# A change to a kernel

A Trainium2 kernel in raw Bass. Each change is traced through the code before it is run; then its result is given, and at the end why.

## The inputs

From the reference program:

~~~python
kernel_name = 'mk_xattn_ffn_d1_seqx_r8_0f091e'
~~~

The reference program's inputs, by name, type and shape:

~~~text
x: float32 [2, 512, 128]
ctx_1024: float32 [2, 77, 128]
mask_Bx1xSxS2_ik1: int32 [2, 1, 512, 77]
L0_xattn_Wv: float32 [8, 8]
L0_xattn_Wk: float32 [8, 8]
L0_xattn_Wq: float32 [8, 8]
L0_xattn_Wo: float32 [128, 128]
L0_xattn_bo: float32 [128]
L0_ffn_router_w: float32 [8, 128]
L0_ffn_w_fc: float32 [8, 512, 128]
L0_ffn_w_proj: float32 [8, 128, 512]
L0_ffn_shared_fc: float32 [512, 128]
L0_ffn_shared_proj: float32 [128, 512]
~~~

## The kernel

This version passes the check below. Parts that the changes do not touch are left out, as marked.

~~~python
from contextlib import ExitStack
import concourse.bass as bass
from concourse import mybir
F32 = mybir.dt.float32
F32R = mybir.dt.float32r
BF16 = mybir.dt.bfloat16
I32 = mybir.dt.int32
U32 = mybir.dt.uint32
ALU = mybir.AluOpType
ACT = mybir.ActivationFunctionType
AX_X = mybir.AxisListType.X
P = 128
B, S, D = 2, 512, 128
NT = B * S // P
TB = S // P
H, HD = 16, 8
SK = 77
SKP = 80
UH = H // 2
JH = 4
NU = NT * 2
UPB = TB * 2
CH = UH * SKP // P
NE = 8
NN = NE + 1
FF = 512
FT = FF // P
TOPK = 2
QLAG = 4
VH = UH * HD
VS = VH + UH
VT_AT = 1
RG = P // JH
PNR = 4
WARM = 9
EPS = 1e-5
MASKED = -1e20
SCALE = 1.0 / float(D) ** 0.5
SMALL = 3 * HD
NDYN = (TOPK * S) // P - 1
TPH = NE + NDYN
NTILE = B * TPH
ROW = D + 4
ID, WT = D, D + 1
SKIP = 4095
GROUP = 4
GPH = -(-TPH // GROUP)
NG = B * GPH
HSLOTS = 8
RSLOTS = 4
YSLOTS = 3 * NT
SET_AFTER = (3, 6)
FIRST_ADDED = 26
XSLOTS = 20
UPBANKS = 3
def xattn_moe(nc, x, ctx_t, mask, small, wo_r, bo, w_all, out):
    ctx = ExitStack()
    with ctx:
        def sb(name, shape, dt):
            return ctx.enter_context(nc.sbuf_tensor(name, shape, dt))
        def sem(name):
            return ctx.enter_context(nc.semaphore(name))
        slots_dram = nc.dram_tensor("slots_dram", (NTILE * P, ROW), F32).ap()
        y_dram = nc.dram_tensor("y_dram", (TOPK * B * S, D), F32).ap()
# ... lines 65 to 98 left out
        SOFT = NDYN * 2 * FF - 2 * UH * SK - 2 * CH * P
        s_sub = p_area[:, SOFT:SOFT + 2 * UH * SK].rearrange("p (i h k) -> p i h k", i=2, h=UH)
        prob_t = p_area[:, SOFT + 2 * UH * SK:].rearrange("p (i c q) -> p i c q", i=2, c=CH)
        FREE_SPARE = SOFT // (2 * FF)
# ... lines 103 to 111 left out
        xn2_t = sb("xn2_t", [P, B, S], F32)
        rows = sb("rows", [P, NT, TOPK, ROW], F32)
        empty = sb("empty", [P, ROW], F32)
        ints = sb("ints", [P, 64], I32)
# ... lines 116 to 119 left out
        before = sb("before", [P, NE, NE], F32)
        below0 = sb("below0", [P, NE, NE], F32)
        shift_first = sb("shift_first", [P, NE], F32)
        moved_first = sb("moved_first", [P, TB, NE], F32)
        slot_first = sb("slot_first", [P, NE, TOPK, TB], F32)
        upper = sb("upper", [P, P], BF16)
        ones = sb("ones", [P, P], BF16)
        top = sb("top", [P, B, TB, NE], F32)
        top_at = sb("top_at", [P, B, TB, NE], U32)
        gap = sb("gap", [P, B, TB], F32)
        gap_exp = sb("gap_exp", [P, B, TB], F32)
        w_den = sb("w_den", [P, B, TB], F32)
        sel = sb("sel", [P, B, TOPK, TB, NE], BF16)
        sel_sum = sb("sel_sum", [P, B, NE], BF16)
        first_slot = sb("first_slot", [P, B, TOPK, TB], F32)
        over = sb("over", [P, NE, NE - 1], F32)
        extra = sb("extra", [P, B, NE], F32)
# ... lines 137 to 140 left out
        slot_e = sb("slot_e", [P, TB, NE], F32)
        slot_sel = sb("slot_sel", [P, TOPK, TB, NE], F32)
        slot_f = sb("slot_f", [P, TOPK, TB], F32)
        slot = sb("slot", [P, B, TOPK, TB], U32)
        tile_end = sb("tile_end", [1, NE], F32)
        tile_cmp = sb("tile_cmp", [1, NDYN, NE - 1], F32)
# ... lines 147 to 149 left out
        xg = g_area[:, :].rearrange("p (i c) -> p i c", c=ROW)
        y_in = [g_area[:, b * TPH * ROW:b * TPH * ROW + TOPK * TB * D].rearrange("p (k t d) -> p k t d", k=TOPK, d=D)
                for b in range(B)]
        hid = sb("hid", [P, HSLOTS, S], F32)
        upper_f = hid[:, 0, 0:P]
        ps = ctx.enter_context(nc.psum_tensor("ps", [P, 8, 512], F32))
        PROB_BANK, KQ_BANK = 4, 5
        PV_BANK, MISC_BANK = 6, 7
        X_BANK = (6, 7, 4, 5)
        V_BANK = 2
        UP_BANK = (0, 1, 2)
        Y_BANK = (3, 4)
        XT_BANK = (5, 6)
        SHARED_BANK = (3, 5)
# ... lines 164 to 189 left out
        at_done, at_read, proj_done, x2_done, var2_ready, rstd2_ready = (sem(n) for n in (
            "at_done", "at_read", "proj_done", "x2_done", "var2_ready", "rstd2_ready"))
        xn2_done, xt2_done, xn2_read, top_read = (sem(n) for n in (
            "xn2_done", "xt2_done", "xn2_read", "top_read"))
        empty_ready, table_ready = sem("empty_ready"), sem("table_ready")
        logit_done, gap_done, gap_exp_done, sel_done, sel_sum_done = (sem(n) for n in (
# ... lines 196 to 203 left out
        def at_least(eng, s, n):
            if n > 0:
                eng.wait_ge(s, n)
        def heads_of(bank):
            return ps[:, bank, 0:JH * SK].rearrange("p (j k) -> p j k", k=SK)
        def weights_of(i):
            j = i % TPH
            return w[:, 1 + j, :] if j < NE else w_spare[:, j - NE, :]
        def tiles_of(g):
            b, q = g // GPH, g % GPH
            return range(b * TPH + q * GROUP, b * TPH + min(TPH, (q + 1) * GROUP))
        def group_of(i):
            j = i % TPH
            return i // TPH * GPH + j // GROUP, j % GROUP == 1
        def block_of(i):
            return FT + i
        LAST_BLOCKS = FT + NTILE
        def downs(u):
            if u < FT:
                return 1
            return u - FT + 2 if u < LAST_BLOCKS else NTILE + 2
        def rank_ps():
            return ps[:, MISC_BANK, 64:64 + (TB + 1) * NE].rearrange("p (t e) -> p t e", e=NE)
        def rows_of(a):
            return a.rearrange("(b p t) d -> p b t d", b=B, p=P)
        def load_y(eng, b, k):
            eng.wait_ge(y_out[b], 16 * TPH)
            rows_k = rows_of(y_dram[k * B * S:(k + 1) * B * S, :])
            eng.dma_start(y_in[b][:, k, :, :], rows_k[:, b, :, :]).then_inc(y_in_done[b], 16)
        block = ctx.enter_context(nc.Block())
        @block.sync
        def _(sp):
# ... lines 236 to 254 left out
            for b in range(B):
                sp.wait_ge(slots_done[b], 16 * TOPK * TB)
                for g in range(b * GPH, (b + 1) * GPH):
                    i = tiles_of(g)
                    sp.dma_start(xg[:, i[0]:i[-1] + 1, :], slots_v[:, i[0]:i[-1] + 1, :]).then_inc(xg_in[g], 16)
                sp.wait_ge(net_done, b + 1)
                for j in range(NDYN):
                    i = b * TPH + NE + j
                    if j == FREE_SPARE:
                        sp.wait_ge(pv_done, NU)
                    if b > 0:
                        sp.wait_ge(down_done, downs(block_of(i - TPH)))
                    if j >= 2:
                        sp.wait_ge(extra_in[j - 2], 16 * (b + 1))
                    n = sp.value_load(tile_net[0:1, b, j:j + 1], min_val=0, max_val=NE - 1)
                    sp.dma_start(weights_of(i), w_all[bass.ds(n + 1, 1), :, :].rearrange("n p c -> p (n c)"))\
                      .then_inc(extra_in[j], 16)
            out_v = rows_of(out)
            for k in range(TOPK):
                load_y(sp, 0, k)
            sp.wait_ge(total_done, 1)
            sp.dma_start(out_v[:, 0, :, :], x2[:, 0:TB, :]).then_inc(out_done, 16)
            load_y(sp, 1, 0)
            sp.wait_ge(total_done, 2)
            sp.dma_start(out_v[:, 1, 0:TB // 2, :], x2[:, TB:TB + TB // 2, :]).then_inc(out_done, 16)
            sp.wait_ge(out_done, 16 * 3)
        @block.gpsimd
        def _(pool):
            steps = [0]
            def link(ins):
                steps[0] += 1
                ins.then_inc(pool_step, 1)
                pool.wait_ge(pool_step, steps[0])
            link(pool.memset(head_mask[:, :], 1.0))
            link(pool.affine_select(out=head_mask[:, :], in_=head_mask[:, :], compare_op=ALU.is_ge, fill=0.0,
                                    base=0, pattern=[[-HD, H]], channel_multiplier=1))
            pool.affine_select(out=head_mask[:, :], in_=head_mask[:, :], compare_op=ALU.is_ge, fill=0.0,
                               base=HD - 1, pattern=[[HD, H]], channel_multiplier=-1).then_inc(head_ready, 1)
            link(pool.memset(ident[:, :], 0.0))
            pool.affine_select(out=ident[:, :], in_=ident[:, :], compare_op=ALU.not_equal, fill=1.0,
                               base=0, pattern=[[-1, P]], channel_multiplier=1).then_inc(ident_ready, 1)
            link(pool.memset(minus_half[:, :], -0.5))
            def root_inverse(i, which, g):
                pool.wait_ge(var_ready, i + 1)
                pool.tensor_tensor(rstd[:, which, g * TB:(g + 1) * TB], var_eps[:, which, g * TB:(g + 1) * TB],
                                   minus_half[:, :], ALU.pow).then_inc(rstd_ready, 1)
            def root_inverse2(q):
                pool.wait_ge(var2_ready, q + 1)
                pool.tensor_tensor(rstd[:, 1, q:q + 1], var_eps[:, 1, q:q + 1], minus_half[:, 0:1], ALU.pow)\
                    .then_inc(rstd2_ready, 1)
            def mask_to_bias(first, last):
                pool.wait_ge(mask_in[first // TB], 16)
                pool.tensor_scalar(mask_bias[:, first:last, :], mask_sb[:, first:last, :],
                                   0.0, MASKED, ALU.is_equal, ALU.mult).then_inc(bias_ready, 1)
            pool.wait_ge(ident_ready, 1)
            pool.tensor_copy(ident_bf[:, :], ident[:, :]).then_inc(ident_ready, 1)
            pool.memset(empty[:, :], 0.0).then_inc(pool_step, 1)
            steps[0] += 1
            pool.wait_ge(pool_step, steps[0])
            pool.memset(empty[:, ID:ID + 1].bitcast(I32), SKIP).then_inc(empty_ready, 1)
            root_inverse(0, 0, 0)
            mask_to_bias(0, 1)
            mask_to_bias(1, TB)
            pool.memset(vblk_t[:, :, :, SK:SKP], 0.0).then_inc(const_ready, 1)
            pool.memset(prob_n[:, :, :, SK:SKP], 0.0).then_inc(const_ready, 1)
            link(pool.memset(head_rows[:, :, :], 1.0))
            link(pool.affine_select(out=head_rows[:, :, :], in_=head_rows[:, :, :], compare_op=ALU.is_ge, fill=0.0,
                                    base=0, pattern=[[P, CH], [-SKP, UH]], channel_multiplier=1))
            link(pool.affine_select(out=head_rows[:, :, :], in_=head_rows[:, :, :], compare_op=ALU.is_ge, fill=0.0,
                                    base=SKP - 1, pattern=[[-P, CH], [SKP, UH]], channel_multiplier=-1))
            def add_bias(b):
                pool.wait_ge(bo_in, 16)
                pool.wait_ge(x_in[b], 16)
                tiles = slice(b * TB, (b + 1) * TB)
                pool.tensor_tensor(x_bo[:, tiles, :], x_sb[:, tiles, :],
                                   bo_sb[:, :].unsqueeze(1).broadcast_to([P, TB, D]), ALU.add)\
                    .then_inc(xbo_ready, 1)
            def v_blocks(b):
                pool.wait_ge(v_read, 1)
                pool.wait_ge(hmask_ready, 2)
                pool.tensor_tensor(vblk_t[:, b, :, 0:SK], v_t[:, b, :].unsqueeze(1).broadcast_to([P, UH, SK]),
                                   half_mask[:, :].unsqueeze(2).broadcast_to([P, UH, SK]),
                                   ALU.mult).then_inc(vblk_t_ready, 1)
            def tables():
                pool.iota(ints[:, 0:16], pattern=[[B * S, TOPK], [S, B], [1, TB]], base=0, channel_multiplier=TB)
                pool.iota(ints[:, 16:24], pattern=[[1, NE]], base=0, channel_multiplier=0)
                pool.iota(ints[:, 24:31], pattern=[[P, NE - 1]], base=P, channel_multiplier=0)
                pool.iota(ints[:, 32:40], pattern=[[-P, NE]], base=(NE - 1) * P, channel_multiplier=0)
                link(pool.iota(ints[:, 40:40 + NDYN], pattern=[[1, NDYN]], base=0, channel_multiplier=0))
                for k in range(TOPK):
                    pool.tensor_copy(rows[:, :, k, ID:ID + 1].rearrange("p t c -> p (t c)").bitcast(I32),
                                     ints[:, NT * k:NT * (k + 1)])
                pool.tensor_copy(iota_e[:, :], ints[:, 16:24])
                pool.tensor_copy(thresholds[:, :], ints[:, 24:31])
                pool.tensor_copy(k_extra[:, :], ints[:, 32:40])
                pool.tensor_copy(iota_tile[:, :], ints[:, 40:40 + NDYN])
                pool.memset(ones[:, :], 1.0)
                pool.memset(rows[:, :, :, WT + 1:ROW], 0.0)
                pool.memset(upper_f, 1.0)
                link(pool.memset(before[:, :, :], 1.0))
                pool.affine_select(out=before[:, :, :], in_=before[:, :, :], compare_op=ALU.is_ge, fill=0.0,
                                   base=-1, pattern=[[1, NE], [-1, NE]], channel_multiplier=0)
                link(pool.affine_select(out=upper_f, in_=upper_f, compare_op=ALU.is_ge, fill=0.0,
                                        base=-1, pattern=[[1, P]], channel_multiplier=-1))
                pool.tensor_copy(upper[:, :], upper_f).then_inc(table_ready, 1)
            v_blocks(0)
            v_blocks(1)
            for b in range(B):
                pool.tensor_copy(v_ones[:, b * CH:(b + 1) * CH, :, VH:VS],
                                 head_rows[:, :, :].unsqueeze(2).broadcast_to([P, CH, 2, UH])).then_inc(vones_ready, 1)
            root_inverse(1, 0, 1)
            mask_to_bias(TB, NT)
            add_bias(0)
            add_bias(1)
            tables()
            for q in range(TB):
                root_inverse2(q)
            def assign():
                link(pool.tensor_scalar(first_slot[:, 0, :, :], top_at[:, 0, :, 0:TOPK].rearrange("p t k -> p k t"),
                                        float(P), 0.0, ALU.mult, ALU.add))
                pool.wait_ge(extra_done, 1)
                link(pool.tensor_tensor(below0[:, :, :], before[:, :, :].rearrange("p e f -> p f e"),
                                        extra[:, 0, :].unsqueeze(2).broadcast_to([P, NE, NE]), ALU.mult))
                link(pool.tensor_tensor(below0[:, 0:4, :], below0[:, 0:4, :], below0[:, 4:8, :], ALU.add))
                link(pool.tensor_tensor(below0[:, 0:2, :], below0[:, 0:2, :], below0[:, 2:4, :], ALU.add))
                pool.tensor_tensor(base_tile[:, 0, :], below0[:, 0, :], below0[:, 1, :], ALU.add).then_inc(base_ready, 1)
                pool.wait_ge(base_ready, 1)
                link(pool.tensor_scalar(shift_first[:, :], base_tile[:, 0, :], float(P), None, ALU.mult))
                link(pool.tensor_tensor(shift_first[:, :], shift_first[:, :], k_extra[:, :], ALU.add))
                link(pool.tensor_scalar(moved_first[:, :, :], rank_sb[:, 0:TB, :], float(P), None, ALU.is_ge))
                link(pool.tensor_tensor(moved_first[:, :, :], moved_first[:, :, :],
                                        shift_first[:, :].unsqueeze(1).broadcast_to([P, TB, NE]), ALU.mult))
                link(pool.tensor_tensor(moved_first[:, :, :], moved_first[:, :, :], rank_sb[:, 0:TB, :], ALU.add))
                at = slot_first
                link(pool.tensor_tensor(at[:, :, :, :].rearrange("p e k t -> p k t e"), sel[:, 0, :, :, :],
                                        moved_first[:, :, :].unsqueeze(1).broadcast_to([P, TOPK, TB, NE]), ALU.mult))
                link(pool.tensor_tensor(at[:, 0:4, :, :], at[:, 0:4, :, :], at[:, 4:8, :, :], ALU.add))
                link(pool.tensor_tensor(at[:, 0:2, :, :], at[:, 0:2, :, :], at[:, 2:4, :, :], ALU.add))
                link(pool.tensor_tensor(at[:, 0, :, :], at[:, 0, :, :], at[:, 1, :, :], ALU.add))
                link(pool.tensor_tensor(at[:, 2, :, :], at[:, 0, :, :], first_slot[:, 0, :, :], ALU.add))
                pool.tensor_copy(slot[:, 0, :, :], at[:, 2, :, :]).then_inc(slot_done, 1)
            root_inverse2(TB)
            assign()
            def send_rows(b, first, last):
                pool.wait_ge(slots_set[b], 16)
                pool.wait_ge(weight_done, b + 1)
                pool.wait_ge(slot_done, b + 1)
                pool.wait_ge(copy_done, TB * (b + 1))
                for i in range(first, last):
                    k, t = i // TB, i % TB
                    pool.indirect_dma_start(
                        out=slots_dram, out_offset=bass.IndirectOffsetOnAxis(ap=slot[:, b, k, t:t + 1], axis=0),
                        in_=rows[:, b * TB + t, k, :], in_offset=None).then_inc(slots_done[b], 16)
            for q in range(TB + 1, NT):
                send_rows(0, 2 * (q - TB - 1), 2 * (q - TB))
                root_inverse2(q)
            send_rows(0, 2 * TB - 2, TOPK * TB)
            send_rows(1, 0, TOPK * TB)
            for i in range(NTILE):
                pool.wait_ge(y_read, i + 1)
                pool.indirect_dma_start(
                    out=y_dram, out_offset=bass.IndirectOffsetOnAxis(ap=xg[:, i, ID:ID + 1].bitcast(U32), axis=0),
                    in_=y_sb[:, i % YSLOTS, :], in_offset=None, bounds_check=TOPK * B * S - 1, oob_is_err=False)\
                    .then_inc(y_out[i // TPH], 16)
        @block.scalar
        def _(act):
            act.dma_start(small_sb[:, :],
                          bass.AP(tensor=small.tensor, offset=0, ap=[[0, H], [SMALL, HD], [1, SMALL]]))\
                .then_inc(small_in, 16)
            act.wait_ge(kv_done, 1)
            act.activation(k_t[:, :], ps[:, PROB_BANK, 0:B * SK], ACT.Copy).then_inc(k_read, 1)
            act.activation(v_t[:, :, :].rearrange("p b k -> p (b k)"), ps[:, V_BANK, 0:B * SK], ACT.Copy)\
                .then_inc(v_read, 1)
            for t in range(TB):
                act.wait_ge(xt_done, t + 1)
                act.activation(xn_t[:, 0, t * P:(t + 1) * P], ps[:, X_BANK[t], 0:P], ACT.Copy).then_inc(xn_read, 1)
            def exps(k):
                act.wait_ge(sub_done, k + 1)
                at_least(act, pt_done, k - PNR + 1)
                if k == 0:
                    act.wait_ge(const_ready, 2)
                act.activation(prob_n[:, k % PNR, :, 0:SK], s_sub[:, k % 2, :, :], ACT.Exp, scale=SCALE)\
                    .then_inc(exp_done, 1)
            def read_transposed(k):
                act.wait_ge(pt_done, k + 1)
                at_least(act, pv_done, k - 1)
                act.activation(prob_t[:, k % 2, :, :].rearrange("p c q -> p (c q)"),
                               ps[:, PROB_BANK:PROB_BANK + 2, :].rearrange("p i s -> p (i s)")[:, 0:CH * P],
                               ACT.Copy).then_inc(pt_read, 1)
            def read_attn(q):
                act.wait_ge(at_done, q + 1)
                act.activation(attn_t[:, :], ps[:, MISC_BANK, 0:P], ACT.Copy).then_inc(at_read, 1)
            def read_xn2(q):
                act.wait_ge(xt2_done, q + 1)
                act.activation(xn2_t[:, q // TB, q % TB * P:(q % TB + 1) * P], ps[:, MISC_BANK, 0:P], ACT.Copy)\
                    .then_inc(xn2_read, 1)
            def gap_exps(b):
                act.wait_ge(gap_done, b + 1)
                act.activation(gap_exp[:, b, :], gap[:, b, :], ACT.Exp).then_inc(gap_exp_done, 1)
            def copy_rows(q):
                act.wait_ge(xn2_done, q + 1)
                act.activation(rows[:, q, 1, 0:D], rows[:, q, 0, 0:D], ACT.Copy).then_inc(copy_done, 1)
            for k in range(NU + 1):
                q = (k - QLAG) // 2
                if VT_AT <= k < VT_AT + 3:
                    c = 4 * (k - VT_AT)
                    n = min(4, B * CH - c)
                    act.wait_ge(vt_done, k - VT_AT + 1)
                    act.activation(v_ones[:, c:c + n, :, 0:VH],
                                   ps[:, MISC_BANK, 0:n * P].rearrange("p (c i v) -> p c i v", i=2, v=VH), ACT.Copy)\
                        .then_inc(vblk_ready, 1)
                if k >= QLAG and k % 2 == 0:
                    if k == QLAG:
                        act.wait_ge(xt_done, NT)
                        act.activation(xn_t[:, 1, :], ps[:, MISC_BANK, :], ACT.Copy).then_inc(xn_read, 1)
                    if k < NU:
                        read_attn(q)
                if k > QLAG and k % 2 == 1:
                    read_xn2(q)
                if k >= 1:
                    read_transposed(k - 1)
                if k < NU:
                    exps(k)
                if k > QLAG and k % 2 == 1:
                    copy_rows(q)
                if k == TB * 2 + QLAG:
                    gap_exps(0)
            def relu(u):
                act.wait_ge(up_done, u + 1)
                at_least(act, square_done, u - RSLOTS + 1)
                act.activation(r[:, u % RSLOTS, :], ps[:, UP_BANK[u % UPBANKS], :], ACT.Relu).then_inc(relu_done, 1)
            def read_group(g):
                i = tiles_of(g)
                act.wait_ge(xgt_done, g + 1)
                at = i[0] % TPH
                act.activation(xg_t[:, at:at + len(i), :],
                               ps[:, XT_BANK[g % 2], 0:len(i) * P].rearrange("p (i q) -> p i q", q=P),
                               ACT.Copy).then_inc(xgt_read, 1)
            def weigh(i):
                act.wait_ge(down_done, downs(block_of(i)))
                if i == YSLOTS:
                    act.wait_ge(y_out[0], 16 * TPH)
                act.activation(y_sb[:, i % YSLOTS, :], ps[:, Y_BANK[i % 2], 0:D], ACT.Copy,
                               scale=xg[:, i, WT:WT + 1]).then_inc(y_read, 1)
            read_attn(NT - 2)
            relu(0)
            read_xn2(NT - 2)
            copy_rows(NT - 2)
            relu(1)
            read_attn(NT - 1)
            relu(2)
            relu(3)
            read_xn2(NT - 1)
            copy_rows(NT - 1)
            gap_exps(1)
            read_group(0)
            for i in range(NTILE):
                relu(block_of(i))
                g, second = group_of(i)
                if second and g + 1 < NG:
                    read_group(g + 1)
                if i >= 2:
                    weigh(i - 2)
            weigh(NTILE - 2)
            weigh(NTILE - 1)
            for u in range(LAST_BLOCKS, LAST_BLOCKS + FT):
                relu(u)
            load_y(act, 1, 1)
            act.wait_ge(total_done, 3)
            act.dma_start(rows_of(out)[:, 1, TB // 2:TB, :], x2[:, TB + TB // 2:NT, :]).then_inc(out_done, 16)
        @block.vector
        def _(dve):
            steps = [0]
            def step(ins):
                steps[0] += 1
                ins.then_inc(dve_step, 1)
            def link(ins):
                step(ins)
                dve.wait_ge(dve_step, steps[0])
            def layer_norm_stats(which, src, g):
                for t in range(g * TB, (g + 1) * TB):
                    last = dve.bn_stats(stats[:, which, t, :], src[:, t, :])
                link(last)
                for t in range(g * TB, (g + 1) * TB):
                    last = dve.bn_aggr(mv[:, which, t, :], stats[:, which, t, :])
                link(last)
                dve.tensor_scalar(var_eps[:, which, g * TB:(g + 1) * TB], mv[:, which, g * TB:(g + 1) * TB, 1],
                                  EPS, None, ALU.add).then_inc(var_ready, 1)
            def layer_norm_apply(i, which, src, dst, g):
                dve.wait_ge(rstd_ready, i + 1)
                for t in range(g * TB, (g + 1) * TB):
                    dve.tensor_scalar(dst[:, t, :], src[:, t, :], mv[:, which, t, 0:1],
                                      rstd[:, which, t:t + 1], ALU.subtract, ALU.mult).then_inc(xn_ready, 1)
# ... lines 548 to 561 left out
            def key_blocks(b):
                dve.wait_ge(kq_done, 1)
                dve.wait_ge(hmask_ready, 1)
                dve.tensor_tensor(kblk[:, b, :, :],
                                  ps[:, KQ_BANK, b * SK:(b + 1) * SK].unsqueeze(1).broadcast_to([P, JH, SK]),
                                  group_mask[:, :].unsqueeze(2).broadcast_to([P, JH, SK]), ALU.mult)\
                    .then_inc(kblk_ready, 1)
            key_blocks(0)
            layer_norm_apply(0, 0, x_sb, xn, 0)
            key_blocks(1)
            def scores_max(k):
                dve.wait_ge(score_done, k + 1)
                dve.tensor_reduce(s_max[:, k % 2, :].rearrange("p (g j) -> p g j", j=JH),
                                  ps[:, 2 * (k % 2):2 * (k % 2) + 2, 0:JH * SK]
                                  .rearrange("p g (j k) -> p g j k", k=SK), AX_X, ALU.max)\
                    .then_inc(max_done, 1)
            def scores_sub(k):
                dve.wait_ge(max_done, k + 1)
                at_least(dve, exp_done, k - 1)
                dve.tensor_tensor(s_sub[:, k % 2, :, :].rearrange("p (g j) k -> p g j k", j=JH),
                                  ps[:, 2 * (k % 2):2 * (k % 2) + 2, 0:JH * SK]
                                  .rearrange("p g (j k) -> p g j k", k=SK),
                                  s_max[:, k % 2, :].rearrange("p (g j) -> p g j", j=JH).unsqueeze(3)
                                  .broadcast_to([P, 2, JH, SK]), ALU.subtract).then_inc(sub_done, 1)
            def attention_out(q):
                dve.wait_ge(pv_done, 2 * q + 2)
                pv = ps[:, PV_BANK, 0:2 * VS].rearrange("p (i v) -> p i v", v=VS)
                dve.reciprocal(sum_rec[:, :, :], pv[:, :, VH:VS]).then_inc(rec_done, 1)
                at_least(dve, at_done, q)
                dve.wait_ge(rec_done, q + 1)
                dve.tensor_tensor(attn[:, :].rearrange("p (i h d) -> p i h d", i=2, d=HD),
                                  pv[:, :, 0:VH].rearrange("p i (h d) -> p i h d", d=HD),
                                  sum_rec[:, :, :].unsqueeze(3).broadcast_to([P, 2, UH, HD]), ALU.mult)\
                    .then_inc(attn_done, 1)
            def residual(q):
                dve.wait_ge(proj_done, q + 1)
                dve.wait_ge(xbo_ready, q // TB + 1)
                dve.tensor_tensor(x2[:, q, :], ps[:, MISC_BANK, 0:D], x_bo[:, q, :], ALU.add).then_inc(x2_done, 1)
                dve.wait_ge(x2_done, q + 1)
                link(dve.bn_stats(stats[:, 1, q, :], x2[:, q, :]))
                link(dve.bn_aggr(mv[:, 1, q, :], stats[:, 1, q, :]))
                dve.tensor_scalar(var_eps[:, 1, q:q + 1], mv[:, 1, q, 1:2], EPS, None, ALU.add).then_inc(var2_ready, 1)
            def norm(q):
                dve.wait_ge(rstd2_ready, q + 1)
                dve.tensor_scalar(rows[:, q, 0, 0:D], x2[:, q, :], mv[:, 1, q, 0:1], rstd[:, 1, q:q + 1],
                                  ALU.subtract, ALU.mult).then_inc(xn2_done, 1)
            def top_of(q):
                b, t = q // TB, q % TB
                dve.wait_ge(logit_done, q + 1)
                link(dve.max(top[:, b, t, :], ps[:, MISC_BANK, 0:NE]))
                dve.max_index(top_at[:, b, t, :], top[:, b, t, :], ps[:, MISC_BANK, 0:NE]).then_inc(top_read, 1)
            def route(b):
                dve.wait_ge(top_read, TB * (b + 1))
                dve.wait_ge(table_ready, 1)
                dve.tensor_tensor(sel[:, b, :, :, :],
                                  top_at[:, b, :, 0:TOPK].rearrange("p t k -> p k t").unsqueeze(3)
                                  .broadcast_to([P, TOPK, TB, NE]),
                                  iota_e[:, :].unsqueeze(1).unsqueeze(1).broadcast_to([P, TOPK, TB, NE]),
                                  ALU.is_equal).then_inc(sel_done, 1)
                dve.tensor_tensor(gap[:, b, :], top[:, b, :, 1], top[:, b, :, 0], ALU.subtract).then_inc(gap_done, 1)
                dve.wait_ge(sel_done, b + 1)
                with nc.allow_low_precision("counts of at most eight"):
                    dve.tensor_reduce(sel_sum[:, b, :], sel[:, b, :, :, :].rearrange("p k t e -> p e k t"),
                                      mybir.AxisListType.XY, ALU.add).then_inc(sel_sum_done, 1)
                if b > 0:
                    step(dve.tensor_scalar(first_slot[:, b, :, :], top_at[:, b, :, 0:TOPK].rearrange("p t k -> p k t"),
                                           float(P), float(b * TPH * P), ALU.mult, ALU.add))
            def read_ranks(b):
                dve.wait_ge(rank_done, b + 1)
                dve.tensor_copy(rank_sb[:, :, :], rank_ps()).then_inc(rank_read, 1)
                dve.wait_ge(rank_read, b + 1)
            def weigh(b):
                tiles = slice(b * TB, (b + 1) * TB)
                dve.wait_ge(gap_exp_done, b + 1)
                link(dve.tensor_scalar(w_den[:, b, :], gap_exp[:, b, :], 1.0, None, ALU.add))
                link(dve.reciprocal(rows[:, tiles, 0, WT], w_den[:, b, :]))
                dve.tensor_tensor(rows[:, tiles, 1, WT], gap_exp[:, b, :], rows[:, tiles, 0, WT], ALU.mult)\
                    .then_inc(weight_done, 1)
            def over_tiles(a):
                return a.unsqueeze(1).broadcast_to([P, TB, NE])
            def count_extra():
                link(dve.tensor_tensor(over[:, :, :], rank_sb[:, TB, :].unsqueeze(2).broadcast_to([P, NE, NE - 1]),
                                       thresholds[:, :].unsqueeze(1).broadcast_to([P, NE, NE - 1]), ALU.is_gt))
                dve.tensor_reduce(extra[:, 0, :], over[:, :, :], AX_X, ALU.add).then_inc(extra_done, 1)
            def assign(b):
                link(dve.tensor_tensor(over[:, :, :], rank_sb[:, TB, :].unsqueeze(2).broadcast_to([P, NE, NE - 1]),
                                       thresholds[:, :].unsqueeze(1).broadcast_to([P, NE, NE - 1]), ALU.is_gt))
                link(dve.tensor_reduce(extra[:, b, :], over[:, :, :], AX_X, ALU.add))
                link(dve.tensor_tensor(below[:, :, :], before[:, :, :],
                                       extra[:, b, :].unsqueeze(1).broadcast_to([P, NE, NE]), ALU.mult))
                link(dve.tensor_reduce(base_tile[:, b, :], below[:, :, :], AX_X, ALU.add))
                link(dve.scalar_tensor_tensor(shift0[:, :], base_tile[:, b, :], float(P), k_extra[:, :],
                                              ALU.mult, ALU.add))
                link(dve.scalar_tensor_tensor(moved[:, :, :], rank_sb[:, 0:TB, :], float(P), over_tiles(shift0[:, :]),
                                              ALU.is_ge, ALU.mult))
                link(dve.tensor_tensor(slot_e[:, :, :], moved[:, :, :], rank_sb[:, 0:TB, :], ALU.add))
                link(dve.tensor_tensor(slot_sel[:, :, :, :], sel[:, b, :, :, :],
                                       slot_e[:, :, :].unsqueeze(1).broadcast_to([P, TOPK, TB, NE]), ALU.mult))
                link(dve.tensor_reduce(slot_f[:, :, :], slot_sel[:, :, :, :], AX_X, ALU.add))
                dve.tensor_tensor(slot[:, b, :, :], slot_f[:, :, :], first_slot[:, b, :, :], ALU.add)\
                    .then_inc(slot_done, 1)
            def nets(b):
                if b == 0:
                    dve.wait_ge(base_ready, 1)
                link(dve.tensor_tensor(tile_end[:, :], base_tile[0:1, b, :], extra[0:1, b, :], ALU.add))
                link(dve.tensor_tensor(tile_cmp[:, :, :],
                                       tile_end[:, 0:NE - 1].unsqueeze(1).broadcast_to([1, NDYN, NE - 1]),
                                       iota_tile[0:1, :].unsqueeze(2).broadcast_to([1, NDYN, NE - 1]), ALU.is_le))
                with nc.allow_low_precision("whole numbers below eight"):
                    dve.tensor_reduce(tile_net[:, b, 0:NDYN], tile_cmp[:, :, :], AX_X, ALU.add).then_inc(net_done, 1)
            for k in range(NU):
                q = (k - QLAG) // 2
                if k >= QLAG and k % 2 == 0:
                    attention_out(q)
                scores_max(k)
                if k == TB * 2 + QLAG:
                    read_ranks(0)
                scores_sub(k)
                if k >= QLAG and k % 2 == 0:
                    residual(q)
                    norm(q)
                if k > QLAG and k % 2 == 1:
                    top_of(q)
                if k == 0:
                    dve.wait_ge(x_in[1], 16)
                    layer_norm_stats(0, x_sb, 1)
                if k == 2:
                    layer_norm_apply(1, 0, x_sb, xn, 1)
                if k == TB * 2 + QLAG - 1:
                    route(0)
                if k == TB * 2 + QLAG:
                    count_extra()
                if k == TB * 2 + QLAG + 1:
                    weigh(0)
                if k == TB * 2 + QLAG + 2:
                    nets(0)
            for q in (NT - 2, NT - 1):
                attention_out(q)
                residual(q)
                norm(q)
                if q < NT - 1:
                    top_of(q)
            def square(u):
                dve.wait_ge(relu_done, u + 1)
                if u >= HSLOTS:
                    dve.wait_ge(down_done, downs(u - HSLOTS))
                dve.tensor_tensor(hid[:, u % HSLOTS, :], r[:, u % RSLOTS, :], r[:, u % RSLOTS, :], ALU.mult)\
                    .then_inc(square_done, 1)
            def add_shared(b):
                tiles = slice(b * TB, (b + 1) * TB)
                dve.wait_ge(down_done, 1 if b == 0 else NTILE + 2)
                dve.tensor_tensor(x2[:, tiles, :], ps[:, SHARED_BANK[b], :].rearrange("p (t d) -> p t d", d=D),
                                  x2[:, tiles, :], ALU.add).then_inc(base_done, 1)
            for u in range(FT):
                square(u)
            top_of(NT - 1)
            route(1)
            weigh(1)
            add_shared(0)
            read_ranks(1)
            assign(1)
            nets(1)
            def add_terms(b, first, last):
                tiles = slice(b * TB + first, b * TB + last)
                dve.wait_ge(y_in_done[b], 16 * TOPK)
                dve.wait_ge(base_done, b + 1)
                for k in range(TOPK):
                    ins = dve.tensor_tensor(x2[:, tiles, :], x2[:, tiles, :], y_in[b][:, k, first:last, :], ALU.add)
                    if k < TOPK - 1:
                        link(ins)
                ins.then_inc(total_done, 1)
            for u in range(FT, LAST_BLOCKS + FT):
                square(u)
                if u == block_of(FIRST_ADDED):
                    add_terms(0, 0, TB)
            add_shared(1)
            add_terms(1, 0, TB // 2)
            add_terms(1, TB // 2, TB)
        @block.tensor
        def _(pe):
            pe.wait_ge(warm_ready, 1)
            def keep_warm(count):
                for _ in range(count):
                    pe.matmul(ps[:, 3, :], lhsT=warm[:, 0:P], rhs=warm[:, :], start=True, stop=True)
            keep_warm(WARM)
            pe.wait_ge(bd_ready, 3)
            pe.wait_ge(ctx_in, 16)
            def bd_of(i):
                return bd[:, i, :, :].rearrange("p h e -> p (h e)")
            pe.matmul(ps[:, PROB_BANK, 0:B * SK], lhsT=bd_of(0), rhs=ctx_sb[:, :], start=True, stop=True)
            pe.matmul(ps[:, V_BANK, 0:B * SK], lhsT=bd_of(2), rhs=ctx_sb[:, :],
                      start=True, stop=True).then_inc(kv_done, 1)
            pe.wait_ge(k_read, 1)
            pe.matmul(ps[:, KQ_BANK, 0:B * SK], lhsT=bd_of(1), rhs=k_t[:, :],
                      start=True, stop=True).then_inc(kq_done, 1)
            def transpose_x(t):
                pe.wait_ge(xn_ready, t + 1)
                if X_BANK[t] == PROB_BANK:
                    pe.wait_ge(k_read, 1)
                if X_BANK[t] == KQ_BANK:
                    pe.wait_ge(kblk_ready, B)
                pe.transpose(ps[:, X_BANK[t], 0:P], xn[:, t, :], ident[:, :]).then_inc(xt_done, 1)
            def transpose_x1():
                pe.wait_ge(vblk_ready, 3)
                for t in range(TB, NT):
                    pe.wait_ge(xn_ready, t + 1)
                    pe.transpose(ps[:, MISC_BANK, (t - TB) * P:(t - TB + 1) * P], xn[:, t, :], ident[:, :])\
                        .then_inc(xt_done, 1)
            def transpose_v(i):
                pe.wait_ge(xn_read, 2)
                at_least(pe, vblk_ready, i)
                pe.wait_ge(const_ready, 1)
                flat = vblk_t[:, :, :, :].rearrange("p b h k -> p (b h k)")
                for j in range(min(4, B * CH - 4 * i)):
                    c = 4 * i + j
                    pe.wait_ge(vblk_t_ready, c // CH + 1)
                    last = pe.transpose(ps[:, MISC_BANK, j * P:(j + 1) * P], flat[:, c * P:(c + 1) * P], ident[:, :])
                last.then_inc(vt_done, 1)
            pe.wait_ge(ident_ready, 1)
            transpose_x(0)
            keep_warm(1)
            transpose_x(1)
            pe.wait_ge(ident_ready, 2)
            def scores(k):
                b, qt, half = k // UPB, k % UPB // 2, k % 2
                if k < UPB:
                    pe.wait_ge(xn_read, qt + 1)
                    pe.wait_ge(bias_ready, 1 if k < 2 else 2)
                if k == 0:
                    pe.wait_ge(kblk_ready, 1)
                if k == 1:
                    pe.wait_ge(v_read, 1)
                if k == UPB:
                    pe.wait_ge(kblk_ready, 2)
                    pe.wait_ge(bias_ready, 3)
                    pe.wait_ge(xn_read, TB + 1)
                at_least(pe, sub_done, k - 1)
                for i in range(2):
                    pe.matmul(heads_of(2 * (k % 2) + i), lhsT=ident_bf[:, :],
                              rhs=mask_bias[:, b * TB + qt, :].unsqueeze(1).broadcast_to([P, JH, SK]),
                              start=True, stop=False)
                q = slice(qt * P, (qt + 1) * P)
                for i in range(2):
                    dims = slice((2 * half + i) * RG, (2 * half + i + 1) * RG)
                    last = pe.matmul(heads_of(2 * (k % 2) + i), lhsT=xn_t[dims, b, q], rhs=kblk[dims, b, :, :],
                                     start=False, stop=True)
                last.then_inc(score_done, 1)
            def transpose_probs(k):
                pe.wait_ge(exp_done, k + 1)
                if k == 0:
                    pe.wait_ge(xn_read, TB)
                at_least(pe, pt_read, k)
                rows_n = prob_n[:, k % PNR, :, :].rearrange("p h k -> p (h k)")
                for c in range(CH):
                    last = pe.transpose(ps[:, PROB_BANK + c // 4, c % 4 * P:(c % 4 + 1) * P],
                                        rows_n[:, c * P:(c + 1) * P], ident[:, :])
                last.then_inc(pt_done, 1)
# ... lines 819 to 831 left out
            def transpose_attn(q):
                pe.wait_ge(attn_done, q + 1)
                if q == 0:
                    pe.wait_ge(xn_read, TB + 1)
                at_least(pe, top_read, q)
                if q == TB:
                    pe.wait_ge(rank_read, 1)
                pe.transpose(ps[:, MISC_BANK, 0:P], attn[:, :], ident[:, :]).then_inc(at_done, 1)
            def project_out(q):
                pe.wait_ge(at_read, q + 1)
                if q == 0:
                    pe.wait_ge(wo_in, 16)
                pe.matmul(ps[:, MISC_BANK, 0:D], lhsT=attn_t[:, :], rhs=wo_sb[:, 0:D],
                          start=True, stop=True).then_inc(proj_done, 1)
            def transpose_xn2(q):
                pe.wait_ge(xn2_done, q + 1)
                pe.transpose(ps[:, MISC_BANK, 0:P], rows[:, q, 0, 0:D], ident[:, :]).then_inc(xt2_done, 1)
            def logits(q):
                pe.wait_ge(xn2_read, q + 1)
                pe.matmul(ps[:, MISC_BANK, 0:NE], lhsT=xn2_t[:, q // TB, q % TB * P:(q % TB + 1) * P],
                          rhs=wo_sb[:, D:D + NE], start=True, stop=True).then_inc(logit_done, 1)
            def ranks(b):
                pe.wait_ge(sel_done, b + 1)
                pe.wait_ge(top_read, TB * (b + 1))
                first = True
                for k in range(TOPK):
                    pe.matmul(rank_ps()[:, 0:TB, :], lhsT=upper[:, :], rhs=sel[:, b, k, :, :], start=first, stop=False)
                    first = False
                    for t in range(TB - 1):
                        pe.matmul(rank_ps()[:, t + 1:TB, :], lhsT=ones[:, :],
                                  rhs=sel[:, b, k, t, :].unsqueeze(1).broadcast_to([P, TB - 1 - t, NE]),
                                  start=False, stop=k == TOPK - 1 and t == TB - 2)
                pe.wait_ge(sel_sum_done, b + 1)
                last = pe.matmul(rank_ps()[:, TB, :], lhsT=ones[:, :], rhs=sel_sum[:, b, :], start=True, stop=True)
                last.then_inc(rank_done, 1)
            for k in range(NU):
                q = (k - QLAG) // 2
                scores(k)
                if k == 1:
                    transpose_x(2)
                    transpose_x(3)
                if VT_AT <= k < VT_AT + 3:
                    transpose_v(k - VT_AT)
                if k == TB * 2 + QLAG:
                    ranks(0)
                elif k >= QLAG and k % 2 == 0:
                    transpose_attn(q)
                if k > QLAG and k % 2 == 1:
                    transpose_xn2(q)
                if k >= 1:
                    transpose_probs(k - 1)
                if k == TB * 2 + QLAG:
                    transpose_attn(q)
                elif k >= QLAG and k % 2 == 0:
                    project_out(q)
                if k > QLAG and k % 2 == 1:
                    logits(q)
                if k >= 2:
                    pv(k - 2)
                if k == VT_AT + 2:
                    transpose_x1()
                if k == TB * 2 + QLAG:
                    project_out(q)
            def first_shared(b):
                return 0 if b == 0 else LAST_BLOCKS
            def up_shared(b, first, last):
                pe.wait_ge(xn2_read, TB * (b + 1))
                for f in range(first, last):
                    u = first_shared(b) + f
                    if u == 0:
                        pe.wait_ge(sub_done, NU - 1)
                        pe.wait_ge(w_in[0], 16)
                    if u == 2:
                        pe.wait_ge(sub_done, NU)
                    at_least(pe, relu_done, u - UPBANKS + 1)
                    pe.matmul(ps[:, UP_BANK[u % UPBANKS], :], lhsT=w[:, 0, f * P:(f + 1) * P], rhs=xn2_t[:, b, :],
                              start=True, stop=True).then_inc(up_done, 1)
            def down_shared(b, first, last):
                if first == 0:
                    pe.wait_ge(square_done, first_shared(b) + FT)
                    if b == 1:
                        pe.wait_ge(xgt_read, NG)
                for t in range(first, last):
                    for f in range(FT):
                        ins = pe.matmul(ps[:, SHARED_BANK[b], t * P:(t + 1) * P],
                                        lhsT=hid[:, (first_shared(b) + f) % HSLOTS, t * P:(t + 1) * P],
                                        rhs=w[:, 0, FF + f * P:FF + (f + 1) * P], start=(f == 0), stop=(f == FT - 1))
                if last == TB:
                    ins.then_inc(down_done, 1)
            def transpose_group(g):
                pe.wait_ge(xg_in[g], 16)
                at_least(pe, xgt_read, g - 1)
                if g == 0:
                    pe.wait_ge(pt_read, NU)
                if g == 1:
                    pe.wait_ge(attn_done, NT)
                for i in tiles_of(g):
                    last = pe.transpose(ps[:, XT_BANK[g % 2], i % TPH % GROUP * P:(i % TPH % GROUP + 1) * P], xg[:, i, 0:D],
                                        ident[:, :])
                last.then_inc(xgt_done, 1)
# ... lines 932 to 946 left out
            def down(i):
                u = block_of(i)
                pe.wait_ge(square_done, u + 1)
                if i == 0:
                    pe.wait_ge(base_done, 1)
                elif i > 1:
                    pe.wait_ge(y_read, i - 1)
                wt = weights_of(i)
                for f in range(FT):
                    last = pe.matmul(ps[:, Y_BANK[i % 2], 0:D], lhsT=hid[:, u % HSLOTS, f * P:(f + 1) * P],
                                     rhs=wt[:, FF + f * P:FF + (f + 1) * P], start=(f == 0), stop=(f == FT - 1))
                last.then_inc(down_done, 1)
# ... lines 959 to 989 left out
def kernel(x, ctx_1024, mask_Bx1xSxS2_ik1, L0_xattn_Wv, L0_xattn_Wk, L0_xattn_Wq, L0_xattn_Wo, L0_xattn_bo,
# ... lines 991 to 1009 left out
    for name, a in arrays.items():
        arrays[name] = a = np.ascontiguousarray(a)
        args.append(nc.dram_tensor(name, a.shape, mybir.dt.from_np(a.dtype), kind="ExternalInput").ap())
    args.append(nc.dram_tensor("out", (B * S, D), F32, kind="ExternalOutput").ap())
# ... lines 1014 to 1017 left out
~~~

## The check

Each version is built for the chip and then run in the instruction-level simulator with its race detector on. The run must end, and the outputs must be finite and agree with the reference within bounds. A version can fail by a data race, a semaphore race, a deadlock, NaN or inf, wrong values, a read of memory that it has not written, or a refusal by the build. The simulator fills memory that was never written with NaN and refuses most reads of bytes that still belong to an earlier tile.

## Change 1, to the kernel above

~~~diff
--- before.py
+++ after.py
@@ -370,6 +370,7 @@
             for q in range(TB):
                 root_inverse2(q)
             def assign():
+                pool.wait_ge(top_read, TB)
                 link(pool.tensor_scalar(first_slot[:, 0, :, :], top_at[:, 0, :, 0:TOPK].rearrange("p t k -> p k t"),
                                         float(P), 0.0, ALU.mult, ALU.add))
                 pool.wait_ge(extra_done, 1)
@@ -393,7 +394,6 @@
                 link(pool.tensor_tensor(at[:, 0, :, :], at[:, 0, :, :], at[:, 1, :, :], ALU.add))
                 link(pool.tensor_tensor(at[:, 2, :, :], at[:, 0, :, :], first_slot[:, 0, :, :], ALU.add))
                 pool.tensor_copy(slot[:, 0, :, :], at[:, 2, :, :]).then_inc(slot_done, 1)
-            root_inverse2(TB)
             assign()
             def send_rows(b, first, last):
                 pool.wait_ge(slots_set[b], 16)
@@ -405,10 +405,13 @@
                     pool.indirect_dma_start(
                         out=slots_dram, out_offset=bass.IndirectOffsetOnAxis(ap=slot[:, b, k, t:t + 1], axis=0),
                         in_=rows[:, b * TB + t, k, :], in_offset=None).then_inc(slots_done[b], 16)
-            for q in range(TB + 1, NT):
-                send_rows(0, 2 * (q - TB - 1), 2 * (q - TB))
-                root_inverse2(q)
-            send_rows(0, 2 * TB - 2, TOPK * TB)
+            root_inverse2(TB)
+            send_rows(0, 0, 3)
+            root_inverse2(TB + 1)
+            send_rows(0, 3, 6)
+            root_inverse2(TB + 2)
+            send_rows(0, 6, TOPK * TB)
+            root_inverse2(TB + 3)
             send_rows(1, 0, TOPK * TB)
             for i in range(NTILE):
                 pool.wait_ge(y_read, i + 1)
@@ -676,6 +679,7 @@
                 scores_max(k)
                 if k == TB * 2 + QLAG:
                     read_ranks(0)
+                    count_extra()
                 scores_sub(k)
                 if k >= QLAG and k % 2 == 0:
                     residual(q)
@@ -689,8 +693,6 @@
                     layer_norm_apply(1, 0, x_sb, xn, 1)
                 if k == TB * 2 + QLAG - 1:
                     route(0)
-                if k == TB * 2 + QLAG:
-                    count_extra()
                 if k == TB * 2 + QLAG + 1:
                     weigh(0)
                 if k == TB * 2 + QLAG + 2:
~~~

### Trace

1. Hunks in order.
 - Pool `assign()` gains `pool.wait_ge(top_read, TB)` ahead of the read of `top_at[:, 0]` into `first_slot[:, 0]`.
 - `root_inverse2(TB)` leaves its place before `assign()`.
 - The send loop becomes `root_inverse2(4)`, rows 0-2, `root_inverse2(5)`, rows 3-5, `root_inverse2(6)`, rows 6-7, `root_inverse2(7)`, then `send_rows(1, 0, 8)`. It touches `var_eps`, `rstd`, `rstd2_ready` and `slots_done[0]`.
 - Vector `count_extra()` at k=12 moves from after `norm(4)` to directly after `read_ranks(0)`. It touches `over`, `extra[:, 0]`, `dve_step` and `extra_done`.

2. Constants: TB=4, NT=8, NU=16, QLAG=4, so `TB * 2 + QLAG` is 12 and there q=4. Vector top_of(q) runs at k=5,7,9,11 for q=0..3, route(0) at k=11, weigh(0) at k=13 and nets(0) at k=14.

3. Does the new wait cover `top_at[:, 0]`? The old cover was `var2_ready` at 5, from residual(4). Now `dve.max_index(top_at[:, b, t, :], ...).then_inc(top_read, 1)` gives 4 after top_of(3). Only Vector raises `top_read`, and its queue is strict FIFO per the Trainium skill's ScalarE/VectorE/GpSimdE statement. Each later top_of also has a link before its max_index. Value 4 therefore means q=0..3 are written; a fifth increment only adds to it. Covered.

4. Who orders the other inputs of `assign()`, now that `var2_ready` 5 is not waited on first? `rank_sb` is written with `rank_read`, Vector waits on `rank_read`, and then count_extra's linked instruction and its reduce raise `extra_done`. `sel[:, 0]` was waited on inside route(0) through `sel_done`. `extra[:, 0]` is the reduce that raises `extra_done` itself. Pool waits `extra_done` 1 before any of these reads. `before` and `k_extra` come from Pool's own `tables()`, followed by two links. Only the first_slot step precedes that wait, and step 3 covers it.

5. Can the new order deadlock? Vector norm(4) at k=12 waits `rstd2_ready` 5, which needs Pool past assign(). Pool there needs `extra_done` 1. In the old Vector position count_extra followed norm(4), which would close a cycle; in the new text it precedes scores_sub(12), residual(4) and norm(4). count_extra needs `rank_done` 1. Tensor's ranks(0) follows scores(12), which needs `sub_done` 11, already issued at k=10; it also needs `sel_done` 1, `top_read` 4 and `sel_sum_done` 1, all from k≤11. `base_ready` is raised by Pool itself. No cycle at k=12.

6. Tensor and Scalar at k=12: transpose_probs(11) needs `exp_done` 12. transpose_attn(4) needs `attn_done` 5, issued first by Vector, and `rank_read` 1. Scalar does read_attn(4), read_transposed(11), exps(12) on `sub_done` 13, then gap_exps(0) on `gap_done` 1. None of these needs norm(4) or Pool. residual(4) gets proj_done from project_out(4), so `var2_ready` 5 follows and root_inverse2(4) releases norm(4).

7. First send: rows 0-2 need `weight_done` 1, `slot_done` 1, `copy_done` 4 and `slots_set[0]`. weigh(0) at k=13 stands after top_of(4), whose chain needs norm(4), already released in step 6. copy_rows(3) is at Scalar k=11. The `slots_set` producer is on left-out lines and its wait is unchanged. Then root_inverse2(5) waits `var2_ready` 6 from k=14, before norm(5). Rows 3-5 need nothing new; root_inverse2(6), rows 6-7 and root_inverse2(7) follow in that order. The nets(0) wait on `base_ready` is met long before.

8. Ranges: 0,1,2 | 3,4,5 | 6,7 give 8 rows; with `k, t = i // TB, i % TB`, i=3 is (0,3) and i=4 is (1,0). `slots_done[0]` reaches 128, as Sync waits. `rstd2_ready` rises in q order 5,6,7,8, matching norm(q).

9. Does a later overwrite overtake Pool? read_ranks(1) rewrites `rank_sb`, and assign(1) raises `slot_done` a second time. Both follow norm(7), which waits `rstd2_ready` 8 from root_inverse2(7), issued after send_rows waited `slot_done` 1. That wait follows every read of `rank_sb`, so the reads are finished and Vector's increment cannot satisfy the first wait.

10. New neighbours: the unlinked copy into `slot[:, 0]` is followed by root_inverse2(4), which touches only `var_eps`, `minus_half` and `rstd`. The indirect DMAs wait on `slot_done`. On Vector, scores_sub(12) after count_extra touches `s_sub`, `s_max` and PSUM, not `over` or `extra`. nets(0) reads `extra[:, 0]` after `base_ready`, which stems from `extra_done`. `thresholds` was covered by `table_ready` in route(0). Arithmetic and operand shapes are unchanged.

11. Forecast: the riskiest change is Pool holding norm(4) back behind assign(). The early `count_extra()` before `scores_sub(12)` closes it, and `top_read` 4 closes the moved read of `top_at`. A pass is expected, with the small remainder on unseen lines.

Verdict before the run: it passes the check (chance of passing: 94 in 100).

### Result

The version passed the check. It also gave the right result on a Trainium2 chip.

## Why change 1 passed

A near version read memory that it had not written, or went out of bounds:

~~~text
RuntimeError: Attempt to read data for sbuf tensor top_at (id: 56) accessed memory that's partially uninitialized
~~~

From that version to this one:

~~~diff
--- before.py
+++ after.py
@@ -371,4 +371,5 @@
                 root_inverse2(q)
             def assign():
+                pool.wait_ge(top_read, TB)
                 link(pool.tensor_scalar(first_slot[:, 0, :, :], top_at[:, 0, :, 0:TOPK].rearrange("p t k -> p k t"),
                                         float(P), 0.0, ALU.mult, ALU.add))
@@ -679,4 +680,5 @@
                 if k == TB * 2 + QLAG:
                     read_ranks(0)
+                    count_extra()
                 scores_sub(k)
                 if k >= QLAG and k % 2 == 0:
@@ -692,6 +694,4 @@
                 if k == TB * 2 + QLAG - 1:
                     route(0)
-                if k == TB * 2 + QLAG:
-                    count_extra()
                 if k == TB * 2 + QLAG + 1:
                     weigh(0)
~~~

The riskiest place is Pool's first read in `assign()`. Once `root_inverse2(TB)` stands after it, the last `var2_ready` value Pool has waited for is 4, raised by `residual(3)` at k=10. Vector runs `top_of(3)` only at k=11, so column t=3 of `top_at[:, 0, :, 0:TOPK]` may be unwritten. `pool.wait_ge(top_read, TB)` closes this, because only `dve.max_index(...).then_inc(top_read, 1)` raises that semaphore. The near version lacks that wait, and its message names `top_at` as partially uninitialized; that t=3 is the missing part is likely, since the message gives no index.

The second place is the order on Vector. `norm(4)` waits `rstd2_ready` 5, which Pool raises only after `assign()`, and `assign()` waits `extra_done` 1. With `count_extra()` after `norm(4)`, as in the near version, Vector and Pool would wait on each other; that hang was not run, because the read failed first. Here `count_extra()` follows `read_ranks(0)` and precedes `scores_sub(12)`, `residual(4)` and `norm(4)`. In the earlier passing kernel `root_inverse2(TB)` ahead of `assign()` protected both: it waited `var2_ready` 5, after `top_of(3)`, and it released `norm(4)` before Pool needed `extra_done`. The deciding rule comes from the code's waits and the message.

The trace in hindsight. The forecast was right. Step 3 decided the read of `top_at`, and step 5 the cycle through `norm(4)`. The passing run settles, for this version, the doubt about `rank_sb` and `slot_done` in step 9 as far as the race detector sees it, and the correct chip result agrees. Step 7 rested on left-out lines for the producer of `slots_set`. Step 6 followed Tensor's k=12 trip up to `project_out(4)` without mentioning `pv(10)`, whose body is left out and which issues before it; the run shows no hang there.

To carry over. When a call that waits on another engine is moved later on its queue, list what its wait also covered for the reads now ahead of it, and check that the other engine's next wait on that call does not stand before the signal the moved-up code needs.
